# A change to a kernel

A Trainium2 kernel in raw Bass. Each change is traced through the code before it is run; then its result is given, and at the end why.

## The inputs

From the reference program:

~~~python
kernel_name = 'mk_metaformer_d2_conv_nhwc768_r4_8c67d3'
~~~

The reference program's inputs, by name, type and shape:

~~~text
x: float32 [1, 16, 16, 192]
L0_conv_w_qkv: float32 [192, 576]
L0_conv_b_qkv: float32 [576]
L0_conv_w_o: float32 [192, 192]
L0_conv_b_o: float32 [192]
L0_conv_rel_pos_h: float32 [31, 16]
L0_conv_rel_pos_w: float32 [31, 16]
L0_ffn_router_W: float32 [8, 192]
L0_ffn_gate_W_0: float32 [432, 192]
L0_ffn_gate_W_1: float32 [528, 192]
L0_ffn_gate_W_2: float32 [624, 192]
L0_ffn_gate_W_3: float32 [752, 192]
L0_ffn_gate_W_4: float32 [896, 192]
L0_ffn_gate_W_5: float32 [1088, 192]
L0_ffn_gate_W_6: float32 [1312, 192]
L0_ffn_gate_W_7: float32 [1584, 192]
L0_ffn_up_W_0: float32 [432, 192]
L0_ffn_up_W_1: float32 [528, 192]
L0_ffn_up_W_2: float32 [624, 192]
L0_ffn_up_W_3: float32 [752, 192]
L0_ffn_up_W_4: float32 [896, 192]
L0_ffn_up_W_5: float32 [1088, 192]
L0_ffn_up_W_6: float32 [1312, 192]
L0_ffn_up_W_7: float32 [1584, 192]
L0_ffn_down_W_0: float32 [192, 432]
L0_ffn_down_W_1: float32 [192, 528]
L0_ffn_down_W_2: float32 [192, 624]
L0_ffn_down_W_3: float32 [192, 752]
L0_ffn_down_W_4: float32 [192, 896]
L0_ffn_down_W_5: float32 [192, 1088]
L0_ffn_down_W_6: float32 [192, 1312]
L0_ffn_down_W_7: float32 [192, 1584]
L1_conv_qkv_w: float32 [576, 192]
L1_conv_qkv_b: float32 [576]
L1_conv_proj_w: float32 [192, 192]
L1_conv_proj_b: float32 [192]
L1_ffn_gate_w: float32 [8, 192]
L1_ffn_gate_b: float32 [8]
L1_ffn_w1: float32 [8, 768, 192]
L1_ffn_b1: float32 [8, 768]
L1_ffn_w2: float32 [8, 192, 768]
L1_ffn_b2: float32 [8, 192]
~~~

## The kernel

This version passes the check below. Parts that the changes do not touch are left out, as marked.

~~~python
from contextlib import ExitStack
import concourse.bass as bass
import numpy as np
from concourse import mybir
P = 128
F32 = mybir.dt.float32
F32R = mybir.dt.float32r
BF16 = mybir.dt.bfloat16
ALU = mybir.AluOpType
ACT = mybir.ActivationFunctionType
AX_X = mybir.AxisListType.X
TOK = 256
TT = TOK // P
# ... lines 14 to 19 stand in the diff
HB = P // SLOT
HG = HEADS // HB
QK = HG * P
SCALE = float(HD) ** -0.5
SLOTS = 96
PASSES = -(-TOK // SLOTS)
JOBS = 2 * TOK // SLOTS
RING = 4
DEPTH = 4
LAG = (2, 1)
TRING = 6
WEIGH_AFTER = (5, 9)
REL = 2 * GRID - 1
REL_W = GRID - 1 + P
E = 8
HID0 = [432, 528, 624, 752, 896, 1088, 1312, 1584]
HID1 = 4 * C
BANK = 512
TILES0 = [-(-h // P) for h in HID0]
SIZE0 = [3 * h + n * C for h, n in zip(HID0, TILES0)]
# ... lines 40 to 46 stand in the diff
C_QK = 3 * P + 4 + E
CONST_W = C_QK + 2 * 2 * HG
# ... lines 49 to 55 stand in the diff
            return ctx.enter_context(nc.sbuf_tensor(name, [P] + shape, dtype))
# ... lines 57 to 64 stand in the diff
        ident, upper = const[:, 0:P], const[:, P:2 * P]
        places = const[:, 2 * P:2 * P + SLOTS]
        small = const[:, 3 * P:C_QK]
        bias_qk = const[:, C_QK:CONST_W].rearrange("p (l g) -> p l g", l=2)
        ones = sb("ones", [P])
        ones_b = sb("ones_b", [P], BF16)
        upper_b = sb("upper_b", [P], BF16)
        table_of = sb("table_of", [1])
        onehot_r = sb("onehot_r", [TOK], F32R)
        bias1 = sb("bias1", [E * TILES1])
        bias2 = sb("bias2", [C])
        x = sb("x", [TT, C])
        xn = sb("xn", [TT, C + CL])
        xnT = sb("xnT", [2, TOK])
# ... lines 79 to 90 left out
        v1 = sb("v1", [TT, HEADS, SLOT])
        neg_max = sb("neg_max", [HEADS, TT])
        probs_room = carve(HB * TT * TOK)
        probs = probs_room.rearrange("p (h t k) -> p h t k", h=HB, t=TT)
# ... lines 95 to 100 left out
        o_tok = sb("o_tok", [TT, C])
        oT = sb("oT", [2, TOK])
        used[0] = 0
        chosen = parts[:].rearrange("p a g t -> p (a g t)")[:, 0:TT * E * SLOTS].rearrange("p (t e s) -> p t e s", t=TT, e=E)
        xn_parts = parts[:].rearrange("p a g t -> p (a g t)")[:, TT * E * SLOTS:TT * E * SLOTS + 2 * TT * (C + CL)]
        xn_hi, xn_lo = (a.rearrange("p (t c) -> p t c", t=TT) for a in (xn_parts[:, 0:TT * (C + CL)], xn_parts[:, TT * (C + CL):]))
# ... lines 107 to 114 left out
        def carve_w0(*shape):
            n = int(np.prod(shape))
            used_w0[0] += n
            names = "abc"[:len(shape)]
            return w0[:, used_w0[0] - n:used_w0[0]].rearrange(f"p ({' '.join(names)}) -> p {' '.join(names)}", **dict(zip(names, shape)))
        JOB_ROOMS = 2
# ... lines 121 to 136 left out
        job_chosen = parts[:].rearrange("p a g t -> p (a g t)")[:, TT * E * SLOTS + 2 * TT * (C + CL):][:, 0:JOBS * TT * SLOTS].rearrange(
# ... lines 138 to 143 left out
        acc = o_tok[:]
# ... lines 145 to 154 left out
        combT = oT[:, 0, :]
        bank = [ctx.enter_context(nc.psum_tensor(f"bank{i}", [P, BANK], F32)) for i in range(8)]
        x_landed, const_landed, par_landed, rel_landed = (sem(s) for s in ("x_landed", "const_landed", "par_landed", "rel_landed"))
        att_landed = [sem(f"att_landed{i}") for i in range(2)]
        rest_landed = sem("rest_landed")
# ... lines 160 to 165 left out
        xnT_psum, xnT_act, xnT_vec = sem("xnT_psum"), sem("xnT_act"), sem("xnT_vec")
# ... lines 167 to 173 left out
        o_psum, o_ready, oT_psum, oT_ready = sem("o_psum"), sem("o_ready"), sem("oT_psum"), sem("oT_ready")
        proj_psum, x_added, x_ready = sem("proj_psum"), sem("x_added"), sem("x_ready")
        router_sum_psum = sem("router_sum_psum")
# ... lines 177 to 258 left out
        def bias1_of(e, u, t):
            at = u * STEPS1 + t
            return bias1[:, e * TILES1 + at:e * TILES1 + at + 1] if e < E else job_bias[:, e - E, at:at + 1]
        def steps_of(layer, e):
            return range(first_step[layer][e], first_step[layer][e + 1])
        def turned_by_act(n):
            return n % 3 == 2
        def wait_probsT(eng, n):
            if turned_by_act(n):
                eng.wait_ge(probsT_act, (n + 1) // 3)
            else:
                eng.wait_ge(probsT_vec, n + 1 - (n + 1) // 3)
        block = ctx.enter_context(nc.Block())
        @block.sync
# ... lines 273 to 282 stand in the diff
            sp.dma_start(bias1[:], bias1_in).then_inc(bias_landed, 16)
            sp.dma_start(bias2[0:E, :], bias2_in).then_inc(bias_landed, 16)
# ... lines 285 to 292 stand in the diff
            def load_job(k):
                expert = sp.value_load(job_regs[0:1, 1 + k:2 + k], min_val=0, max_val=E - 1)
                if k >= JOB_ROOMS:
                    sp.wait_ge(main[1]["hidden_used"], first_step[1][E + k - JOB_ROOMS + 1])
                at = job_weights_at[k % JOB_ROOMS]
                sp.dma_start(w0[:, at:at + SIZE1], experts1[:, bass.ds(expert, 1), :].rearrange("p e c -> p (e c)")).then_inc(job_landed[k], 16)
            jobs(sp, load_job, lambda k: None)
            sp.wait_ge(x_ready, 4)
            sp.dma_start(out.rearrange("(t p) c -> p t c", p=P), x[:]).then_inc(out_landed, 16)
            sp.wait_ge(out_landed, 16)
        @block.gpsimd
        def _(pool):
            nc.gpsimd.memset(v1[:, :, :, HD:HD + 1], 1.0).then_inc(ones_set, 1)
            nc.gpsimd.memset(v1[:, :, :, HD + 1:SLOT], 0.0).then_inc(ones_set, 1)
            nc.gpsimd.memset(ones[:], 1.0).then_inc(ones_set, 1)
            pool.wait_ge(ones_set, 3)
            nc.gpsimd.memset(xe_lo[CL:P, :, 0, :], 0.0).then_inc(zeros_set, 1)
            pool.wait_ge(zeros_set, 1)
            nc.gpsimd.memset(xe_lo[0:CL, :, 1, :], 0.0).then_inc(zeros_set, 1)
            pool.wait_ge(zeros_set, 2)
            pool.wait_ge(const_landed, 16)
            for n in range(4):
                pool.wait_ge(stats_ready, n + 1)
                nc.gpsimd.tensor_tensor(rstd[:], var_eps[:], small[:, 0:1].to_broadcast([P, TT]), ALU.pow).then_inc(rstd_ready, 1)
                if n == 2:
                    pool.wait_ge(stats_redone, 1)
                    nc.gpsimd.tensor_tensor(rstd[:], var_eps[:], small[:, 0:1].to_broadcast([P, TT]), ALU.pow).then_inc(rstd_redone, 1)
                if n == 0:
                    pool.wait_ge(rel_landed, 32)
                    nc.gpsimd.tensor_copy(onehot_r[:], onehot[:]).then_inc(ones_set, 1)
                    nc.gpsimd.tensor_copy(ones_b[:], ones[:]).then_inc(ones_set, 1)
# ... lines 324 to 335 left out
                else:
# ... lines 337 to 339 left out
                    nc.gpsimd.tensor_tensor(xn_lo, xn[:], xn_hi.bitcast(F32), ALU.subtract).then_inc(xn_split, 1)
                    if layer == 0:
                        pool.wait_ge(xn_split, 1)
                        pool.wait_ge(xnT_psum, 2)
                        nc.gpsimd.tensor_tensor(acc, x[:], xn[:, :, 0:C], ALU.add).then_inc(acc_ready, 1)
                    pool.wait_ge(place_ready, layer + 1)
                    pool.wait_ge(gate_ready, layer + 1)
                    pool.wait_ge(probsT_psum, (layer + 1) * HEADS)
                    if layer == 1:
                        pool.wait_ge(xn_split, 2)
                        nc.gpsimd.memset(job_xe_lo, 0.0).then_inc(zeros_job, 1)
                        pool.wait_ge(zeros_job, 1)
                    for e in range(E):
                        for t in range(TT):
                            nc.gpsimd.tensor_scalar(weighted[:, t, e, :], places, place[:, t, e:e + 1], gate[:, t, e:e + 1],
                                                    ALU.is_equal, ALU.mult).then_inc(weighted_ready, 1)
        @block.scalar
# ... lines 357 to 365 stand in the diff
                act.wait_ge(o_psum, layer * HEADS + (g + 1) * HB)
                act.wait_ge(q_split, HG * (layer + 1))
                nc.scalar.copy(qT[:, g, :], bank[6 + g % 2][:, 0:TOK]).then_inc(o_copied, 1)
            def copy_weightedT(layer, pair):
                act.wait_ge(weightedT_psum, 4 * layer + pair + 1)
                nc.scalar.copy(weightedT[0:SLOTS, 2 * pair:2 * pair + 2].rearrange("p e t -> p (e t)"),
                               weightedT_bank(pair)[0:SLOTS, :]).then_inc(weightedT_act, 1)
            def stream(layer, sems, ns, main_layer=None):
                for n in ns:
                    e, t, m = steps_of_layer[layer][n]
                    if layer == 0:
                        act.wait_ge(sems["up_psum"], n + 1)
                        if n >= 2:
# ... lines 379 to 391 left out
            for layer in range(2):
# ... lines 393 to 400 left out
                if layer == 0:
                    act.wait_ge(rel_psum, 1)
                    for half in range(2):
                        rows = relT[:].rearrange("p g (r c) -> p r g c", c=GRID)[:, 8 * half:8 * half + 8]
                        nc.scalar.activation(rows, bank[5 + half][:, 0:HG * P].rearrange("p (r g c) -> p r g c", r=8, g=HG),
                                             ACT.Copy, scale=small[:, 1:2]).then_inc(rel_half, 1)
                for h in range(HEADS + 2):
                    if h < HEADS:
                        head = layer * HEADS + h
                        act.wait_ge(max_ready, head + 1)
                        if head >= HB:
                            act.wait_ge(probsT_psum, head - HB + 1)
# ... lines 413 to 416 left out
                        for t in range(TT):
                            nc.scalar.activation(probs[:, h % HB, t, :], bank[h % HB][:, t * TOK:(t + 1) * TOK], ACT.Exp,
                                                 bias=neg_max[:, h, t:t + 1]).then_inc(probs_ready, 1)
                    if h >= 2 and turned_by_act(layer * HEADS + h - 2):
                        head = layer * HEADS + h - 2
                        act.wait_ge(probsT_psum, head + 1)
                        if head % TRING >= TRING - 3:
                            act.wait_ge(k_split, HG * (layer + 1))
                            act.wait_ge(rel_split, HG)
                        if head >= TRING:
                            act.wait_ge(o_psum, head - TRING + 1)
                        nc.scalar.copy(probsT[:, head % TRING], bank[4 + head % 2][:]).then_inc(probsT_act, 1)
                    if h >= HB + 3 and (h - 3) % HB == 0:
# ... lines 430 to 438 stand in the diff
                    nc.scalar.activation(ex[:, t], logit[:, t], ACT.Exp, bias=neg_top[:, t:t + 1],
                                         accum_out=total[:, t:t + 1]).then_inc(exp_ready, 1)
                if layer == 0:
                    load_table(ACT.Silu)
                act.wait_ge(o_psum, (layer + 1) * HEADS)
                for batch in range(2):
                    act.wait_ge(xe_psum, 4 * layer + 2 * batch + 1)
                    nc.scalar.copy(xe_hi[:, 4 * batch:4 * batch + 4], bank[2 * batch][:, 0:4 * SLOTS].rearrange("p (e s) -> p e s", e=4)).then_inc(xe_act, 1)
                if layer == 1:
                    act.wait_ge(bias_landed, 32)
                if layer == 0:
                    most = largest_count(act)
# ... lines 451 to 459 left out
        def _(dve):
# ... lines 461 to 469 left out
            def norm(n):
                done = [0] * TT
                for t in range(TT):
                    if n % 2 == 1:
                        dve.wait_ge(x_added, TT * (n // 2) + t + 1)
                    if n == 2:
                        dve.wait_ge(moe_done, t + 1)
                    done[t] = tick(nc.vector.bn_stats(stats[:, t, :], x[:, t, :]))
                for t in range(TT):
                    dve.wait_ge(vec_step, done[t])
                    done[t] = tick(nc.vector.bn_aggr(mean_var[:, t, :], stats[:, t, :]))
                dve.wait_ge(vec_step, done[TT - 1])
# ... lines 482 to 488 stand in the diff
                                            ALU.subtract, ALU.mult).then_inc(xn_ready, 1)
                    if n % 2 == 1:
                        nc.vector.tensor_scalar(xn[:, t, C:C + CL], x[:, t, P:C], mean_var[:, t, 0:1], rstd[:, t:t + 1],
# ... lines 492 to 498 stand in the diff
                for t in range(TT):
                    dve.wait_ge(redo_step, t + 1)
                    nc.vector.bn_stats(stats[:, t, :], x[:, t, :]).then_inc(redo_step, 1)
                for t in range(TT):
                    dve.wait_ge(redo_step, TT + t + 1)
                    nc.vector.bn_aggr(mean_var[:, t, :], stats[:, t, :]).then_inc(redo_step, 1)
                dve.wait_ge(redo_step, 3 * TT)
                nc.vector.tensor_scalar(var_eps[:], mean_var[:, :, 1], LN_EPS[2], None, ALU.add).then_inc(stats_redone, 1)
                dve.wait_ge(rstd_redone, 1)
                for t in range(TT):
                    nc.vector.tensor_scalar(xn[:, t, 0:C], x[:, t, :], mean_var[:, t, 0:1], rstd[:, t:t + 1],
                                            ALU.subtract, ALU.mult).then_inc(xn_redone, 1)
            def attend(layer):
# ... lines 512 to 519 left out
                for g in range(HG):
# ... lines 521 to 524 left out
                    if g == 0:
                        dve.wait_ge(v_psum, layer + 1)
                        dve.wait_ge(par_landed, 16)
                        for t in range(TT):
                            nc.vector.tensor_tensor(v1[:, t, :, 0:HD], bank[4][:, t * C:(t + 1) * C].rearrange("p (h d) -> p h d", d=HD),
                                                    par[:, layer, B_V:B_V + C].rearrange("p (h d) -> p h d", d=HD), ALU.add).then_inc(v_ready, 1)
                if layer == 0:
                    dve.wait_ge(rel_psum, 2)
                    dve.wait_ge(rel_half, 2)
                    for g in range(HG):
                        for half, b in enumerate((7, 3)):
                            cols = relT[:, g, :].rearrange("p (r c) -> p c r", c=GRID)[:, 8 * half:8 * half + 8]
                            new = bank[b][:, 0:HG * P].rearrange("p (c g r) -> p c g r", c=8, g=HG)[:, :, g]
                            nc.vector.scalar_tensor_tensor(cols, new, small[:, 2:3], cols, ALU.mult, ALU.add).then_inc(rel_ready, 1)
                        dve.wait_ge(rel_ready, 2 * (g + 1))
                        nc.vector.tensor_copy(rel_hi[:, g], relT[:, g]).then_inc(rel_rounded, 1)
                for h in range(HEADS + 2):
                    if h < HEADS:
                        dve.wait_ge(scores_psum, layer * HEADS + h + 1)
                        nc.vector.tensor_reduce(neg_max[:, h, :], bank[h % HB][:].rearrange("p (t k) -> p t k", t=TT),
# ... lines 545 to 554 left out
                def normalise(part, heads):
                    dve.wait_ge(o_turned, 2 * layer + part + 1)
                    n = heads.stop - heads.start
                    for t in range(TT):
                        o = bank[t][:, 0:QK].rearrange("p (h d) -> p h d", d=SLOT)[:, heads]
                        step(nc.vector.reciprocal(o_sum[:, t, heads], o[:, :, HD]))
                        nc.vector.tensor_tensor(o_tok[:, t, HD * heads.start:HD * heads.stop].rearrange("p (h d) -> p h d", d=HD), o[:, :, 0:HD],
                                                o_sum[:, t, heads].unsqueeze(2).to_broadcast([P, n, HD]), ALU.mult).then_inc(o_ready, 1)
                normalise(0, slice(0, 2 * HB))
                dve.wait_ge(router_sum_psum, layer + 1)
                nc.vector.tensor_scalar(router_sum[:], bank[5][:, TT * E:(TT + 1) * E], -1.0, None, ALU.mult)
                normalise(1, slice(2 * HB, HEADS))
# ... lines 567 to 571 left out
            def round_xn(layer):
                dve.wait_ge(xn_ready, xn_count(2 * layer + 1))
                dve.wait_ge(scores_psum, (layer + 1) * HEADS)
                nc.vector.tensor_copy(xn_hi, xn[:]).then_inc(xn_rounded, 1)
            def route(layer):
                dve.wait_ge(logit_psum, layer + 1)
                done = [steps[0]] * TT
                def both(make):
# ... lines 580 to 582 left out
                both(lambda t: nc.vector.scalar_tensor_tensor(logit[:, t], router_sum[:], mean_var[:, t, 0:1], bank[5][:, t * E:(t + 1) * E],
                                                              ALU.mult, ALU.add))
                both(lambda t: nc.vector.scalar_tensor_tensor(logit[:, t], logit[:, t], rstd[:, t:t + 1], par[:, layer, B_GATE:B_GATE + E],
# ... lines 586 to 592 left out
                both(lambda t: nc.vector.tensor_scalar(gate[:, t], ex[:, t], total[:, t:t + 1], None, ALU.mult))
                rank = small[:, 4:4 + E]
                for k, values in enumerate((gate, tmp)):
                    both(lambda t: nc.vector.tensor_reduce(top[:, t:t + 1], values[:, t], AX_X, ALU.max))
                    both(lambda t: nc.vector.scalar_tensor_tensor(ranked[:, t], values[:, t], top[:, t:t + 1], rank, ALU.is_equal, ALU.mult))
                    both(lambda t: nc.vector.tensor_reduce(rank_top[:, t:t + 1], ranked[:, t], AX_X, ALU.max))
                    if k == 0:
                        both(lambda t: nc.vector.tensor_scalar(picks[:, t], ranked[:, t], rank_top[:, t:t + 1], None, ALU.is_equal))
                        both(lambda t: nc.vector.scalar_tensor_tensor(tmp[:, t], picks[:, t], -2.0, gate[:, t], ALU.mult, ALU.add))
# ... lines 602 to 606 left out
                if layer == 1:
# ... lines 608 to 610 left out
                    last = nc.vector.tensor_tensor(gate[:], gate[:], red[:, 5].unsqueeze(2).to_broadcast([P, TT, E]), ALU.mult)
# ... lines 612 to 664 left out
            def number_jobs():
# ... lines 666 to 668 left out
                step(nc.vector.tensor_tensor(job_is, places[:, 0:E].unsqueeze(1).to_broadcast([P, JOBS, E]),
                                             job_expert.unsqueeze(2).to_broadcast([P, JOBS, E]), ALU.is_equal))
# ... lines 671 to 674 left out
            def place_jobs():
                for values, result in ((place, job_place), (gate, job_gate)):
                    product = job_tmp[:, 0:TT * JOBS * E].rearrange("p (t j e) -> p t j e", t=TT, j=JOBS)
                    step(nc.vector.tensor_tensor(product, job_is.unsqueeze(1).to_broadcast([P, TT, JOBS, E]),
                                                 values[:].unsqueeze(2).to_broadcast([P, TT, JOBS, E]), ALU.mult))
                    step(nc.vector.tensor_reduce(result, product, AX_X, ALU.add))
                step(nc.vector.tensor_tensor(job_place, job_place, job_base.unsqueeze(1).to_broadcast([P, TT, JOBS]), ALU.subtract))
                product = job_tmp.rearrange("p (j t e) -> p j t e", j=JOBS, t=TILES1)
                step(nc.vector.tensor_tensor(product, job_is.unsqueeze(2).to_broadcast([P, JOBS, TILES1, E]),
                                             bias1[:].rearrange("p (e t) -> p t e", e=E).unsqueeze(1).to_broadcast([P, JOBS, TILES1, E]), ALU.mult))
# ... lines 685 to 690 left out
            def copy_tokens(done, tokens, new_hi, new_lo):
                hi, lo = tokens
                nc.vector.tensor_copy(hi, new_hi).then_inc(done, 1)
                for half in range(2):
                    rows = slice(CL * half, CL * (half + 1))
                    nc.vector.tensor_copy(lo[rows, half], new_lo[rows]).then_inc(done, 1)
# ... lines 697 to 718 left out
            def experts(layer):
                dve.wait_ge(scores_psum, (layer + 1) * HEADS)
                for batch in range(2):
                    some = slice(4 * batch, 4 * batch + 4)
                    for t in range(TT):
                        nc.vector.tensor_tensor(chosen[:, t, some], places.unsqueeze(1).to_broadcast([P, 4, SLOTS]),
                                                place[:, t, some].unsqueeze(2).to_broadcast([P, 4, SLOTS]), ALU.is_equal).then_inc(chosen_ready, 1)
# ... lines 726 to 728 left out
                for batch in range(2):
                    dve.wait_ge(xe_psum, 4 * layer + 2 * batch + 2)
                    for half in range(2):
                        rows = slice(CL * half, CL * (half + 1))
                        nc.vector.tensor_copy(xe_lo[rows, 4 * batch:4 * batch + 4, half, :],
# ... lines 734 to 772 left out
            for t in range(TT):
                nc.vector.tensor_tensor(x[:, t, :], x[:, t, :], bank[4][:, t * C:(t + 1) * C], ALU.add).then_inc(x_ready, 2)
        @block.tensor
        def _(pe):
            def keep_clock(n, b=3):
                pe.wait_ge(ones_set, 3)
                for _ in range(n):
                    nc.tensor.matmul(bank[b][:, 0:P], ones[:], ones[:], start=True, stop=True)
            def norm_T(n):
                if n % 2 == 0:
                    pe.wait_ge(xn_ready, xn_count(n))
                if n == 2:
                    pe.wait_ge(moe_done, TT)
# ... lines 786 to 807 stand in the diff
                pe.wait_ge(q_split, HG * layer + g + 1)
                pe.wait_ge(k_rounded, HG * layer + g + 1)
                pe.wait_ge(k_split, HG * layer + g + 1)
                if layer == 0:
                    pe.wait_ge(rel_split, g + 1)
                for h in heads:
                    if layer * HEADS + h >= HB:
                        pe.wait_ge(probs_ready, TT * (layer * HEADS + h - HB + 1))
                terms = [(q_parts, k_hi), (q_parts, k_lo)]
                if layer == 0:
                    terms += [(rel_hi, None), (rel_lo, None)]
                for t in range(TT):
                    for i, (left, right) in enumerate(terms):
                        for h in heads:
                            b = h % HB
                            rows = slice(SLOT * b, SLOT * (b + 1))
                            last = nc.tensor.matmul(bank[b][:, t * TOK:(t + 1) * TOK], left[rows, g, t * P:(t + 1) * P],
                                                    right[rows, g, :] if right is not None else onehot_r[rows, :],
                                                    start=i == 0, stop=i == len(terms) - 1, tile_position=(SLOT * b, 0))
                            if t == TT - 1 and i == len(terms) - 1:
                                last.then_inc(scores_psum, 1)
            def turn(layer, h):
# ... lines 830 to 833 left out
                for k in range(TT):
                    for t in range(TT):
                        at = k * TOK + t * P
                        last = nc.tensor.transpose(bank[4 + head % 2][:, at:at + P], probs[:, h % HB, t, k * P:(k + 1) * P], ident)
                last.then_inc(probsT_psum, 1)
            def weigh(layer, g):
                heads = range(layer * HEADS + g * HB, layer * HEADS + (g + 1) * HB)
                for head in heads[-3:]:
                    wait_probsT(pe, head)
                if g >= 2:
                    pe.wait_ge(o_copied, HG * layer + g - 1)
                for k in range(TT):
                    for b, head in enumerate(heads):
                        ins = nc.tensor.matmul(bank[6 + g % 2][SLOT * b:SLOT * (b + 1), 0:TOK], v1[:, k, g * HB + b, :],
                                               probsT[:, head % TRING, k, :], start=k == 0, stop=k == TT - 1,
                                               tile_position=(0, SLOT * b))
# ... lines 850 to 865 stand in the diff
                if layer == 0:
                    pe.wait_ge(rel_landed, 32)
                    pe.wait_ge(q_ready, HG)
                    for axis, banks in enumerate(((5, 6), (7, 3))):
                        order = "p g (r c) -> p r g c" if axis == 0 else "p g (r c) -> p c g r"
                        lines = qT[:].rearrange(order, c=GRID)
                        for i in range(GRID):
                            if (axis, i) == (1, GRID // 2):
                                pe.wait_ge(q_rounded, HG)
                            window = rel_t[:, axis, GRID - 1 - i:GRID - 1 - i + P]
                            at = (i % 8) * HG * GRID
                            last = nc.tensor.matmul(bank[banks[i // 8]][:, at:at + HG * GRID], window, lines[:, i],
                                                    start=True, stop=True)
# ... lines 879 to 886 left out
                    pe.wait_ge(rel_ready, 2 * HG)
                scores(layer, 1)
                pe.wait_ge(v_ready, TT * (layer + 1))
                for h in range(HEADS):
                    if h % 2 == 0 and 0 < h and h + 2 < HEADS:
                        scores(layer, h // 2 + 1)
                    turn(layer, h)
                    if h in WEIGH_AFTER:
                        weigh(layer, WEIGH_AFTER.index(h))
                pe.wait_ge(o_copied, HG * layer + 2)
                for t in range(TT):
                    for g in range(2):
# ... lines 899 to 910 stand in the diff
                    last = nc.tensor.transpose(bank[t][:, 2 * P:3 * P], qT[:, 2, t * P:(t + 1) * P], ident)
# ... lines 912 to 926 stand in the diff
                for t in range(TT):
                    last = project_tokens(bank[5][:, t * E:(t + 1) * E], t, slice(W_ROUTER, W_ROUTER + E))
                last.then_inc(logit_psum, 1)
                keep_clock(KEEP_ROUTE)
            def places_of(layer):
                pe.wait_ge(picked, TT * (layer + 1))
                pe.wait_ge(ones_set, 6)
                both = mask[:].rearrange("p t e -> p (t e)")
                nc.tensor.matmul(bank[4][:, 0:TT * E], upper_b[:], both, start=True, stop=False, skip_group_check=True)
                nc.tensor.matmul(bank[4][:, E:2 * E], ones_b[:], mask[:, 0], start=False, stop=True, skip_group_check=True)
                for t in range(TT):
                    last = nc.tensor.matmul(bank[4][:, 2 * E:3 * E], ones_b[:], mask[:, t], start=False, stop=t == TT - 1,
                                            skip_group_check=True)
                last.then_inc(place_psum, 1)
                keep_clock(KEEP_PLACE)
            def gather(out_ap, c, tokens, ready=None):
                for i, part in enumerate((xn_hi, xn_lo)):
                    for t in range(TT):
                        if ready is not None and i == 0:
                            pe.wait_ge(chosen_ready, ready + t + 1)
                        last = nc.tensor.matmul(out_ap, part[:, t, c * P:(c + 1) * P], tokens(t),
                                                start=i == 0 and t == 0, stop=i == 1 and t == TT - 1)
                return last
            def first_products(layer, n, tokens, begin):
                e, t, m = steps_of_layer[layer][n]
                hi, lo = tokens
                if layer == 0:
                    long, short = (t * P, HID0[e] + t * P), 2 * HID0[e] + t * P
# ... lines 955 to 965 stand in the diff
                    pe.wait_ge(sems["y_ready"], e - 1)
                wait_hidden(pe, layer, sems, n)
                for u in range(layer + 1):
                    at = 3 * HID0[e] + t * C if layer == 0 else HID1 + HID1 // 2 + (t + u * STEPS1) * C
                    ins = nc.tensor.matmul(y_bank(e)[0:SLOTS, 0:C], hidden[0:m, n % RING, u], w0[0:m, begin + at:begin + at + C],
                                           start=t == 0 and u == 0, stop=n + 1 == first_step[layer][e + 1] and u == layer)
                ins.then_inc(sems["hidden_used"], 1)
            def combine(layer, sems, e, turned, first, last):
                pe.wait_ge(sems["y_ready"], e + 1)
                for t in range(TT):
                    ins = nc.tensor.matmul(bank[4][:, t * C:(t + 1) * C], turned[0:SLOTS, t * P:(t + 1) * P], y_out[0:SLOTS, e % 2, :],
                                           start=first and t == 0, stop=last, skip_group_check=True)
                ins.then_inc(sems["combined"], 1)
            def turn_weighted(layer, pair):
                for e in (2 * pair, 2 * pair + 1):
                    pe.wait_ge(weighted_ready, TT * (E * layer + e + 1))
                    for t in range(TT):
                        at = (e % 2) * TOK + t * P
                        last = nc.tensor.transpose(weightedT_bank(pair)[0:SLOTS, at:at + P], weighted[:, t, e, :], ident)
                last.then_inc(weightedT_psum, 1)
            def experts(layer):
# ... lines 987 to 992 left out
                if layer == 1:
                    pe.wait_ge(gate_ready, 2)
                    for t in range(TT):
                        last = nc.tensor.transpose(bank[5][0:E, P + t * P:P + (t + 1) * P], gate[:, t, :], ident)
                    last.then_inc(combT_psum, 1)
                sems, lag = main[layer], LAG[layer]
                begin = OFF0 if layer == 0 else [e * SIZE1 for e in range(E)]
                landed = (e0_landed, e1_landed)[layer]
                for n in main_steps[layer]:
# ... lines 1002 to 1011 left out
                    if n == lag:
                        pe.wait_ge(place_ready, layer + 1)
                        pe.wait_ge(counts_ready, layer + 1)
                        if layer == 1:
                            pe.wait_ge(combT_ready, 1)
                            pe.wait_ge(bias_landed, 32)
                            for i in range(TT):
                                nc.tensor.matmul(bank[4][:, i * C:(i + 1) * C], combT[0:E, i * P:(i + 1) * P], bias2[0:E, :],
                                                 start=i == 0, stop=False, skip_group_check=True)
                    if (e, t) == (1, 0):
                        pe.wait_ge(weightedT_act, 2 * layer + 1)
                    first_products(layer, n, tokens_of(e), begin[e]).then_inc(sems["up_psum"], 1)
                    if n >= lag:
                        down(layer, sems, n - lag, begin[steps_of_layer[layer][n - lag][0]])
# ... lines 1026 to 1038 left out
                for n in main_steps[layer][-lag:]:
                    down(layer, sems, n, begin[E - 1])
# ... lines 1041 to 1051 left out
            def extra(i, e):
# ... lines 1053 to 1056 left out
                for t in range(TT):
                    last = nc.tensor.transpose(bank[7][0:SLOTS, t * P:(t + 1) * P], weighted[:, t, 0, :], ident)
# ... lines 1059 to 1073 left out
            def gather_job(k):
# ... lines 1075 to 1079 left out
                for t in range(TT):
                    last = nc.tensor.transpose(bank[7][0:SLOTS, TOK + t * P:TOK + (t + 1) * P], job_weighted[:, k, t], ident)
# ... lines 1082 to 1084 left out
            def job(k):
                sems, ns = main[1], steps_of(1, E + k)
                begin = job_weights_at[k % JOB_ROOMS]
# ... lines 1088 to 1091 left out
                for n in ns:
                    wait_hidden(pe, 1, sems, n - DEPTH)
                    first_products(1, n, tokens_of(E + k), begin).then_inc(sems["up_psum"], 1)
                    if n - LAG[1] in ns:
                        down(1, sems, n - LAG[1], begin)
                combine_last(E + k - 1)
                for n in ns[-LAG[1]:]:
                    down(1, sems, n, begin)
            def second_layer():
# ... lines 1101 to 1103 left out
                router(1)
                places_of(1)
                experts(1)
            keep_clock(KEEP_START)
            pe.wait_ge(const_landed, 16)
            norm_T(0)
            attend(0)
            norm_T(1)
            router(0)
            places_of(0)
            experts(0)
def lay_out(inputs):
    f = {k: np.asarray(v) for k, v in inputs.items()}
    def heads_apart(w):
        w = w.reshape(w.shape[0], HEADS, 1, HD)
# ... lines 1119 to 1125 stand in the diff
    def apart_bias(b_qkv):
        return heads_apart(b_qkv[None, 0:2 * C].reshape(2, C)).reshape(2 * HG, P).T
    w = np.stack([
        layer_weights(f["L0_conv_w_qkv"], f["L0_conv_w_o"], f["L0_ffn_router_W"].T),
        layer_weights(f["L1_conv_qkv_w"].T, f["L1_conv_proj_w"].T, f["L1_ffn_gate_w"].T)])
    no_bias = np.zeros((E,), np.float32)
    params = np.stack([layer_params(f["L0_conv_b_qkv"], f["L0_conv_b_o"], no_bias),
                       layer_params(f["L1_conv_qkv_b"], f["L1_conv_proj_b"], f["L1_ffn_gate_b"])], axis=1)
    rel = np.zeros((HB, SLOT, 2, REL_W), np.float32)
    for axis, name in enumerate(("L0_conv_rel_pos_h", "L0_conv_rel_pos_w")):
        for b in range(HB):
            at = SLOT * b + GRID * axis
            rel[b, 0:HD, axis, at:at + REL] = f[name][::-1].T
    key = np.arange(TOK)
    slot = np.arange(P) % SLOT
    onehot = np.where(slot[:, None] < GRID, key // GRID == slot[:, None], key % GRID == slot[:, None] - GRID)
    ranks = np.broadcast_to(np.arange(E, 0, -1), (P, E))
    masks = np.stack([slot < GRID, slot >= GRID, -1.0 * (slot >= GRID)], axis=1)
    numbers = np.arange(P)
    const = np.concatenate([np.eye(P), numbers[:, None] < numbers, np.broadcast_to(numbers + 1, (P, P)),
                            np.full((P, 1), -0.5), masks, ranks, apart_bias(f["L0_conv_b_qkv"]), apart_bias(f["L1_conv_qkv_b"]),
                            onehot], axis=1).astype(np.float32)
    blocks = []
    for e in range(E):
        gate, up, down = f[f"L0_ffn_gate_W_{e}"].T, f[f"L0_ffn_up_W_{e}"].T, f[f"L0_ffn_down_W_{e}"].T
        down = np.pad(down, ((0, TILES0[e] * P - HID0[e]), (0, 0))).reshape(TILES0[e], P, C)
        blocks += [gate[0:P], up[0:P], np.concatenate([gate[P:C], up[P:C]]), down.transpose(1, 0, 2).reshape(P, -1)]
    experts0 = np.concatenate(blocks, axis=1)
    w1 = f["L1_ffn_w1"].transpose(2, 0, 1)
    lo = w1[P:C].reshape(CL, E, 2, HID1 // 2).transpose(2, 0, 1, 3).reshape(P, E, HID1 // 2)
# ... lines 1156 to 1162 stand in the diff
    return {k: np.ascontiguousarray(v, dtype=np.float32) for k, v in arrays.items()}
def kernel(**inputs):
    import concourse.bacc as bacc
    from concourse.bass_utils import run_bass_kernel_spmd
    nc = bacc.Bacc("TRN2", target_bir_lowering=False, num_devices=1)
    arrays = lay_out(inputs)
    args = [nc.dram_tensor(f"{name}_dram", a.shape, F32, kind="ExternalInput").ap() for name, a in arrays.items()]
    out = nc.dram_tensor("out_dram", (TOK, C), F32, kind="ExternalOutput").ap()
    metaformer_kernel(nc, *args, out)
    result = run_bass_kernel_spmd(nc, [{f"{name}_dram": a for name, a in arrays.items()}], core_ids=[0])
    return result.results[0]["out_dram"].reshape(1, GRID, GRID, C)
~~~

## The check

Each version is built for the chip and then run in the instruction-level simulator with its race detector on. The run must end, and the outputs must be finite and agree with the reference within bounds. A version can fail by a data race, a semaphore race, a deadlock, NaN or inf, wrong values, a read of memory that it has not written, or a refusal by the build. The simulator fills memory that was never written with NaN and refuses most reads of bytes that still belong to an earlier tile. The race detector takes semaphore waits and drains, with what follows from them, as order. Queue order serves between TensorE's matmuls and transposes, except in the row-tile case below; on another engine it does not order a compute instruction's write after an earlier compute instruction's read, whatever the distance. It also counts as data races, when nothing orders them, two engines on one PSUM bank and 32-partition quadrant, reads included; two matmuls from different row tiles of one tiling mode into one bank and quadrant; and two Pool instructions in which different Q7 cores both read or both write the same 16 partitions, the cores being counted from each operand's start partition. A wait on an engine's compute instruction covers its earlier compute instructions. Most reads of SBUF or PSUM bytes last written under another tensor's name are refused, padding included.

## Change 1, to the kernel above

~~~diff
--- before.py
+++ after.py
@@ -14,6 +14,7 @@
 GRID = 16
 C = 192
 CL = C - P
+CH = C // 2
 HEADS = 12
 HD = C // HEADS
 SLOT = 32
@@ -40,7 +41,7 @@
 OFF0 = [sum(SIZE0[:e]) for e in range(E + 1)]
 TILES1 = HID1 // P
 SIZE1 = HID1 + HID1 // 2 + TILES1 * C
-W_QK, W_V, W_OUT, W_ROUTER = 0, 2 * QK, 2 * QK + C, 2 * QK + 2 * C
+W_Q, W_K, W_V, W_OUT, W_ROUTER = 0, QK, 2 * QK, 2 * QK + C, 2 * QK + 2 * C
 W_END = W_ROUTER + E
 B_V, B_O, B_GATE = 0, C, 2 * C
 B_END = B_GATE + E
@@ -49,7 +50,7 @@
 SCRATCH = HG * TOK * 3 + (HB + TRING - 3) * TT * TOK
 KEEP_START, KEEP_SCORES, KEEP_ROUTE, KEEP_PLACE, KEEP_NORM = 12, (10, 7), 15, 3, 16
 LN_EPS = [1e-6, 1e-5, 1e-6, 1e-5]
-def metaformer_kernel(nc, x_in, weights_hi, weights_lo, params, rel_in, const_in, experts0, experts1,
+def metaformer_kernel(nc, x_in, weights, params, rel_in, const_in, experts0, experts1,
                       bias1_in, bias2_in, out):
     with ExitStack() as ctx:
         def sb(name, shape, dtype=F32):
@@ -57,8 +58,7 @@
         def sem(name):
             return ctx.enter_context(nc.semaphore(name))
         w0 = sb("w0", [OFF0[E]])
-        att_hi = sb("att_hi", [W_END])
-        att_lo = sb("att_lo", [W_END])
+        att = sb("att", [2, W_END])
         par = sb("par", [2, B_END])
         rel_t = sb("rel_t", [2, REL_W])
         const = sb("const", [CONST_W])
@@ -273,10 +273,8 @@
         def _(sp):
             sp.dma_start(x[:], x_in.rearrange("(t p) c -> p t c", p=P)).then_inc(x_landed, 16)
             sp.dma_start(const[:], const_in[:, 0:CONST_W]).then_inc(const_landed, 16)
-            sp.dma_start(att_hi[:, 0:W_V], weights_hi[0][:, 0:W_V]).then_inc(att_landed[0], 16)
-            sp.dma_start(att_lo[0:CL, 0:W_V], weights_lo[0][:, 0:W_V]).then_inc(att_landed[0], 16)
-            sp.dma_start(att_hi[:, W_V:W_END], weights_hi[0][:, W_V:W_END]).then_inc(rest_landed, 16)
-            sp.dma_start(att_lo[0:CL, W_V:W_END], weights_lo[0][:, W_V:W_END]).then_inc(rest_landed, 16)
+            sp.dma_start(att[0:CH, :, 0:W_V], weights[0][:, :, 0:W_V]).then_inc(att_landed[0], 16)
+            sp.dma_start(att[0:CH, :, W_V:W_END], weights[0][:, :, W_V:W_END]).then_inc(rest_landed, 16)
             sp.dma_start(par[:], params).then_inc(par_landed, 16)
             sp.dma_start(rel_t[:], rel_in).then_inc(rel_landed, 16)
             sp.dma_start(onehot[:], const_in[:, CONST_W:CONST_W + TOK]).then_inc(rel_landed, 16)
@@ -285,8 +283,7 @@
             for e in range(E):
                 sp.dma_start(w0[:, OFF0[e]:OFF0[e + 1]], experts0[:, OFF0[e]:OFF0[e + 1]]).then_inc(e0_landed[e], 16)
             sp.wait_ge(logit_psum, 1)
-            sp.dma_start(att_hi[:], weights_hi[1]).then_inc(att_landed[1], 16)
-            sp.dma_start(att_lo[0:CL, :], weights_lo[1]).then_inc(att_landed[1], 16)
+            sp.dma_start(att[0:CH], weights[1]).then_inc(att_landed[1], 16)
             sp.wait_ge(q_psum, 2)
             for e in range(E):
                 sp.dma_start(w0[:, e * SIZE1:(e + 1) * SIZE1], experts1[:, e]).then_inc(e1_landed[e], 16)
@@ -357,9 +354,9 @@
         def _(act):
             def norm_T(n):
                 act.wait_ge(xnT_psum, n + 1)
-                nc.scalar.copy(xnT[:, 0, :], bank[6][:, 0:TOK]).then_inc(xnT_act, 1)
+                nc.scalar.copy(xnT[0:CH, 0, :], bank[6][0:CH, 0:TOK]).then_inc(xnT_act, 1)
                 if n == 2:
-                    nc.scalar.copy(xnT[0:CL, 1, :], bank[7][0:CL, 0:TOK]).then_inc(xnT_vec, 1)
+                    nc.scalar.copy(xnT[0:CH, 1, :], bank[7][0:CH, 0:TOK]).then_inc(xnT_vec, 1)
             def load_table(func):
                 nc.scalar.activation(table_of[0:1, :], ones[0:1, 0:1], func)
             def copy_o(layer, g):
@@ -430,9 +427,9 @@
                         copy_o(layer, (h - 3) // HB - 1)
                 copy_o(layer, HG - 1)
                 act.wait_ge(oT_psum, 2 * layer + 1)
-                nc.scalar.copy(oT[:, 0, :], bank[7][:, 0:TOK]).then_inc(oT_ready, 1)
+                nc.scalar.copy(oT[0:CH, 0, :], bank[7][0:CH, 0:TOK]).then_inc(oT_ready, 1)
                 act.wait_ge(oT_psum, 2 * layer + 2)
-                nc.scalar.copy(oT[0:CL, 1, :], bank[2][0:CL, 0:TOK]).then_inc(oT_ready, 1)
+                nc.scalar.copy(oT[0:CH, 1, :], bank[2][0:CH, 0:TOK]).then_inc(oT_ready, 1)
                 norm_T(2 * layer + 1)
                 for t in range(TT):
                     act.wait_ge(logit_ready, TT * layer + t + 1)
@@ -482,7 +479,7 @@
                 nc.vector.tensor_scalar(var_eps[:], mean_var[:, :, 1], LN_EPS[n], None, ALU.add).then_inc(stats_ready, 1)
                 if n % 2 == 1:
                     dve.wait_ge(xnT_psum, n + 1)
-                    nc.vector.tensor_copy(xnT[0:CL, 1, :], bank[7][0:CL, 0:TOK]).then_inc(xnT_vec, 1)
+                    nc.vector.tensor_copy(xnT[0:CH, 1, :], bank[7][0:CH, 0:TOK]).then_inc(xnT_vec, 1)
                 dve.wait_ge(rstd_ready, n + 1)
                 for t in range(TT):
                     nc.vector.tensor_scalar(xn[:, t, 0:C], x[:, t, :], mean_var[:, t, 0:1], rstd[:, t:t + 1],
@@ -492,7 +489,7 @@
                                                 ALU.subtract, ALU.mult).then_inc(xn_ready, 1)
                 if n == 0:
                     dve.wait_ge(xnT_psum, n + 1)
-                    nc.vector.tensor_copy(xnT[0:CL, 1, :], bank[7][0:CL, 0:TOK]).then_inc(xnT_vec, 1)
+                    nc.vector.tensor_copy(xnT[0:CH, 1, :], bank[7][0:CH, 0:TOK]).then_inc(xnT_vec, 1)
             def redo_norm():
                 for t in range(TT):
                     nc.vector.tensor_tensor(x[:, t, :], acc[:, t], bank[4][:, t * C:(t + 1) * C], ALU.add).then_inc(redo_step, 1)
@@ -786,22 +783,24 @@
                 for t in range(TT):
                     cols = slice(t * P, (t + 1) * P)
                     if n % 2 == 0:
-                        nc.tensor.transpose(bank[6][:, cols], xn[:, t, 0:P], ident)
-                        last = nc.tensor.transpose(bank[7][0:CL, cols], xn[:, t, P:C], ident)
+                        nc.tensor.transpose(bank[6][0:CH, cols], xn[:, t, 0:CH], ident)
+                        last = nc.tensor.transpose(bank[7][0:CH, cols], xn[:, t, CH:C], ident)
                     else:
                         pe.wait_ge(x_added, TT * (n // 2) + t + 1)
-                        nc.tensor.transpose(bank[6][:, cols], x[:, t, 0:P], ident)
-                        last = nc.tensor.transpose(bank[7][0:CL, cols], x[:, t, P:C], ident)
+                        nc.tensor.transpose(bank[6][0:CH, cols], x[:, t, 0:CH], ident)
+                        last = nc.tensor.transpose(bank[7][0:CH, cols], x[:, t, CH:C], ident)
                 last.then_inc(xnT_psum, 1)
                 pe.wait_ge(xnT_act, n + 1)
                 pe.wait_ge(xnT_vec, n + 1)
-            def project(out_ap, cols):
-                nc.tensor.matmul(out_ap, att_hi[:, cols], xnT[:, 0, :], start=True, stop=False)
-                return nc.tensor.matmul(out_ap, att_lo[0:CL, cols], xnT[0:CL, 1, :], start=False, stop=True)
+            def project(out_ap, at):
+                for half in range(2):
+                    last = nc.tensor.matmul(out_ap, att[0:CH, half, at:at + P], xnT[0:CH, half, :], start=half == 0, stop=half == 1)
+                return last
             def project_tokens(out_ap, t, cols):
-                tok = slice(t * P, (t + 1) * P)
-                nc.tensor.matmul(out_ap, xnT[:, 0, tok], att_hi[:, cols], start=True, stop=False)
-                return nc.tensor.matmul(out_ap, xnT[0:CL, 1, tok], att_lo[0:CL, cols], start=False, stop=True)
+                for half in range(2):
+                    last = nc.tensor.matmul(out_ap, xnT[0:CH, half, t * P:(t + 1) * P], att[0:CH, half, cols],
+                                            start=half == 0, stop=half == 1)
+                return last
             def scores(layer, pair):
                 heads = (2 * pair, 2 * pair + 1)
                 g = heads[0] // HB
@@ -850,16 +849,16 @@
                         if k == TT - 1:
                             ins.then_inc(o_psum, 1)
             def attend(layer):
-                pe.wait_ge(att_landed[layer], 32)
+                pe.wait_ge(att_landed[layer], 16)
                 for g in range(HG):
                     last = project(bank[g // 2][:, (g % 2) * TOK:(g % 2 + 1) * TOK],
-                                   slice(W_QK + QK + g * P, W_QK + QK + (g + 1) * P))
+                                   W_K + g * P)
                 last.then_inc(k_psum, 1)
                 for g in range(HG):
-                    last = project(bank[2 + g // 2][:, (g % 2) * TOK:(g % 2 + 1) * TOK], slice(W_QK + g * P, W_QK + (g + 1) * P))
+                    last = project(bank[2 + g // 2][:, (g % 2) * TOK:(g % 2 + 1) * TOK], W_Q + g * P)
                 last.then_inc(q_psum, 1)
                 if layer == 0:
-                    pe.wait_ge(rest_landed, 32)
+                    pe.wait_ge(rest_landed, 16)
                 for t in range(TT):
                     last = project_tokens(bank[4][:, t * C:(t + 1) * C], t, slice(W_V, W_V + C))
                 last.then_inc(v_psum, 1)
@@ -899,12 +898,13 @@
                         last = nc.tensor.transpose(bank[t][:, g * P:(g + 1) * P], qT[:, g, t * P:(t + 1) * P], ident)
                 last.then_inc(o_turned, 1)
                 weigh(layer, HG - 1)
-                nc.tensor.matmul(bank[5][:, TT * E:(TT + 1) * E], ones[:], att_hi[:, W_ROUTER:W_ROUTER + E], start=True, stop=False)
-                nc.tensor.matmul(bank[5][:, TT * E:(TT + 1) * E], ones[0:CL, :], att_lo[0:CL, W_ROUTER:W_ROUTER + E],
-                                 start=False, stop=True).then_inc(router_sum_psum, 1)
+                for half in range(2):
+                    last = nc.tensor.matmul(bank[5][:, TT * E:(TT + 1) * E], ones[0:CH, :], att[0:CH, half, W_ROUTER:W_ROUTER + E],
+                                            start=half == 0, stop=half == 1)
+                last.then_inc(router_sum_psum, 1)
                 pe.wait_ge(o_ready, TT * (2 * layer + 1))
                 for t in range(TT):
-                    last = nc.tensor.transpose(bank[7][:, t * P:(t + 1) * P], o_tok[:, t, 0:P], ident)
+                    last = nc.tensor.transpose(bank[7][0:CH, t * P:(t + 1) * P], o_tok[:, t, 0:CH], ident)
                 last.then_inc(oT_psum, 1)
                 pe.wait_ge(o_copied, HG * (layer + 1))
                 for t in range(TT):
@@ -912,15 +912,15 @@
                 last.then_inc(o_turned, 1)
                 pe.wait_ge(oT_ready, 2 * layer + 1)
                 for t in range(TT):
-                    nc.tensor.matmul(bank[4][:, t * C:(t + 1) * C], oT[:, 0, t * P:(t + 1) * P], att_hi[:, W_OUT:W_OUT + C],
+                    nc.tensor.matmul(bank[4][:, t * C:(t + 1) * C], oT[0:CH, 0, t * P:(t + 1) * P], att[0:CH, 0, W_OUT:W_OUT + C],
                                      start=t == 0, stop=False, skip_group_check=True)
                 pe.wait_ge(o_ready, TT * (2 * layer + 2))
                 for t in range(TT):
-                    last = nc.tensor.transpose(bank[2][0:CL, t * P:(t + 1) * P], o_tok[:, t, P:C], ident)
+                    last = nc.tensor.transpose(bank[2][0:CH, t * P:(t + 1) * P], o_tok[:, t, CH:C], ident)
                 last.then_inc(oT_psum, 1)
                 pe.wait_ge(oT_ready, 2 * layer + 2)
                 for t in range(TT):
-                    last = nc.tensor.matmul(bank[4][:, t * C:(t + 1) * C], oT[0:CL, 1, t * P:(t + 1) * P], att_lo[0:CL, W_OUT:W_OUT + C],
+                    last = nc.tensor.matmul(bank[4][:, t * C:(t + 1) * C], oT[0:CH, 1, t * P:(t + 1) * P], att[0:CH, 1, W_OUT:W_OUT + C],
                                             start=False, stop=True, skip_group_check=True)
                 last.then_inc(proj_psum, 1)
             def router(layer):
@@ -955,11 +955,12 @@
                 else:
                     long, short = (t * P, (STEPS1 + t) * P), HID1 + t * P
                 tile = up_bank(n)[0:m]
-                for u in range(2):
-                    nc.tensor.matmul(tile[:, u], w0[:, begin + long[u]:begin + long[u] + m], hi, start=u == 0, stop=False,
-                                     skip_group_check=True)
-                return nc.tensor.matmul(tile.rearrange("p u s -> p (u s)"), w0[:, begin + short:begin + short + m],
-                                        lo.rearrange("p u s -> p (u s)"), start=False, stop=True, skip_group_check=True)
+                nc.tensor.matmul(tile[:, 0], w0[:, begin + long[0]:begin + long[0] + m], hi, start=True, stop=False,
+                                 skip_group_check=True)
+                nc.tensor.matmul(tile.rearrange("p u s -> p (u s)"), w0[:, begin + short:begin + short + m],
+                                 lo.rearrange("p u s -> p (u s)"), start=False, stop=False, skip_group_check=True)
+                return nc.tensor.matmul(tile[:, 1], w0[:, begin + long[1]:begin + long[1] + m], hi, start=False, stop=True,
+                                        skip_group_check=True)
             def down(layer, sems, n, begin):
                 e, t, m = steps_of_layer[layer][n]
                 if t == 0 and e >= 2:
@@ -1119,7 +1120,8 @@
         return np.concatenate([w, w], axis=2).reshape(w.shape[0], QK)
     def layer_weights(qkv, w_out, router):
         q, k, v = qkv[:, 0:C], qkv[:, C:2 * C], qkv[:, 2 * C:3 * C]
-        return np.concatenate([heads_apart(q), heads_apart(k), v, w_out, router], axis=1)
+        both = np.concatenate([heads_apart(q), heads_apart(k), v, w_out, router], axis=1)
+        return both.reshape(2, CH, W_END).transpose(1, 0, 2)
     def layer_params(b_qkv, b_out, b_gate):
         rows = np.concatenate([b_qkv[2 * C:3 * C], b_out, b_gate])
         return np.broadcast_to(rows, (P, rows.size))
@@ -1156,7 +1158,7 @@
     w2 = f["L1_ffn_w2"].transpose(0, 2, 1).reshape(E, TILES1, P, C).transpose(2, 0, 1, 3).reshape(P, E, TILES1 * C)
     experts1 = np.concatenate([w1[0:P], lo, w2], axis=2)
     arrays = {
-        "x": f["x"].reshape(TOK, C), "weights_hi": w[:, 0:P], "weights_lo": w[:, P:C], "params": params,
+        "x": f["x"].reshape(TOK, C), "weights": w, "params": params,
         "rel": rel.reshape(P, 2, REL_W), "const": const, "experts0": experts0, "experts1": experts1,
         "bias1": f["L1_ffn_b1"].reshape(E * TILES1, P).T, "bias2": f["L1_ffn_b2"],
     }
~~~

### Trace

1. The hunks in order.
 - Constants: `CH = C // 2` = 96; `W_QK` becomes `W_Q = 0`, `W_K = QK` = 384; the other offsets are unchanged.
 - Signature: one `weights` replaces `weights_hi` and `weights_lo`.
 - SBUF: `att [2, W_END]` replaces `att_hi` and `att_lo`.
 - SP: three DMAs replace six, on `att_landed[0]`, `rest_landed`, `att_landed[1]`.
 - ACT: `xnT` copies from banks 6 and 7, and `oT` copies from banks 7 and 2, now use rows 0:96.
 - DVE: `xnT` half 1 copies from bank 7 use rows 0:96.
 - PE: `norm_T`, `project`, `project_tokens`, the `attend` waits, the router sum in bank 5, the `o_tok` transposes and the output projection in bank 4 use two halves of 96.
 - PE `first_products`: the `lo` matmul moves between the two `hi` ones.
 - Host: `layer_weights` is reshaped and `arrays` has one weights entry.

2. Host layout. `both` has rows C = 192 and columns 384 + 384 + 192 + 192 + 8 = 1160. `W_END` = 2·384 + 2·192 + 8 = 1160. `reshape(2, CH, W_END).transpose(1, 0, 2)` puts row 96·half + r at [r, half]. Stacked, the array is (2, 96, 2, 1160), so `weights[0][:, :, 0:W_V]` is (96, 2, 768) against `att[0:CH, :, 0:W_V]` of the same shape. The dict order x, weights, params, rel, const, experts0, experts1, bias1, bias2 equals the signature order. SBUF holds 2·1160 floats as before, so there is no growth.

3. Semaphore counts. Each DMA adds 16. `att_landed[0]` now gets one DMA, and `pe.wait_ge(att_landed[layer], 16)` matches; layer 1 also gets one. `rest_landed` gets one and the wait is 16. With a single DMA per semaphore, 16 means that everything landed, as the Trainium skill's DMA page states. Could a left-out line still wait for 32? No printed line does; nothing more can be said of the hidden ones.

4. Overwrite of `att` for layer 1. SP waits `logit_psum, 1`, incremented by the last `project_tokens` of `router(0)`. The other layer 0 readers (q, k, v, router sum, output projection) are earlier PE instructions, and matmuls complete in program order by the TensorE page. The write into `att[0:CH]` follows them all. PE reads it again first in `attend(1)`, after `att_landed[1]`.

5. Unwritten rows. Rows 96:128 of `att`, `xnT` and `oT` may now stay unwritten. Every printed read of `att` is `att[0:CH, ...]`; of `xnT`, `xnT[0:CH, ...]`; of `oT`, `oT[0:CH, ...]` or `combT[0:E, ...]`. Rows 64:96 of half 1, formerly unused, are written by `xnT[0:CH, 1, :]` (DVE for n = 0, 1, 3 and ACT for n = 2) and by `oT[0:CH, 1, :]` (ACT). No printed NaN source remains.

6. `norm_T`, n = 0. PE transposes `xn[:, 0, 0:96]` and `xn[:, 0, 96:192]` into columns 0:128 of banks 6 and 7, then t = 1 into 128:256. The input is [128, 96], the output [96, 128] starting at partition 0; `turn_weighted` uses this same shape with SLOTS = 96. `last` increments `xnT_psum` after all four. ACT copies half 0 and DVE half 1; PE waits `xnT_act` 1 and `xnT_vec` 1. For n = 1 and n = 3 the source is `x` after `x_added`. For n = 2 ACT supplies both increments. Counts stay n + 1.

7. Does quadrant 2 of bank 7, newly written by `norm_T`, meet another engine? In n = 1 the earlier accesses of bank 7 by other engines are DVE's copy in `norm(0)`, covered by `xnT_vec`, DVE's reads for `relT`, over 128 rows and covered by `rel_ready`, the `copy_o` of g = 1, over 128 rows and covered by `o_copied`, and the `oT` copy, covered by `oT_ready`. For n = 2 PE waits `moe_done, TT`; the printed uses of bank 7 in `extra` and `gather_job` are rows 0:96, which include quadrants 0 and 1 that `norm_T` already wrote. A reader of quadrant 2 alone is not printed for that bank. Before n = 3 the same `oT_ready` waits stand.

8. Output projection. `normalise(0, slice(0, 8))` writes `o_tok` columns 0:128 and `normalise(1, slice(8, 12))` columns 128:192. Does the shifted boundary read too early? The first transposes take 0:96, inside 0:128, after `o_ready` TT·(2·layer+1). The second take 96:192, which spans both parts, after TT·(2·layer+2). Both are covered. Weight rows pair: half 0 with `att[0:CH, 0, W_OUT...]`, half 1 with index 1.

9. Banks there. Bank 7 transposes shrink from 128 to 96 rows. Bank 2 grows from 64 to 96 rows; its latest earlier readers are the ACT Exp and DVE reduce of scores, both over full rows, so waits that order quadrants 0 and 1 order quadrant 2. The ACT copy finishes before `oT_ready` releases PE to go on to the xe gather. The open group is in bank 4, so the transposes' clearing of written bits in bank 2 cannot hurt it. Bank 4: t = 0 starts, t = 1 overwrites cleared bits, and the second half accumulates onto both.

10. `project` and router. k, g = 0: `att[0:96, half, 384:512]` with `xnT[0:96, half, :]`, into [128, 256]; g = 2 reads 640:768, ending at `W_V`. q, g = 2 reads 256:384. Each pair is start then stop, consecutive, so a start on a bank's other half clears only bits of finished groups. The router sum over `ones[0:CH]` and both halves sums all 192 rows. K = 96 starts at partition 0, like `turned[0:SLOTS]` in `combine`; no second row tile enters these banks beside them.

11. `first_products`. The new order is: `tile[:, 0]` with start=True, `lo` over both u with start=False, `tile[:, 1]` with start=False. Could `lo` add to stale data at u = 1? The PSUM page states that `first_mm` clears the whole 2 KiB bank over the written quadrants and that a later write adds where a bit is set and overwrites where it is clear, element by element. So u = 0 accumulates, u = 1 is overwritten with `lo`, and then `hi` adds to u = 1. All three use the same m rows, so a partial quadrant (m = 48 for e = 0, t = 3) is consistent. The page warns about two open groups in one bank; the passing version also had one start per tile, so no second start falls between the three.

12. Does `lo` now run before its data is ready? The function has no wait between the three matmuls, in either order, so whatever waits precede the call covered `hi` and `lo` alike before the first. The exact waits of lines 1002 to 1011 are left out. The returned instruction is still the last of the three, and `.then_inc(sems["up_psum"], 1)` marks completion of all, since PE completes in order. First, middle and last n do the same.

13. Values. The sums over 192 rows are only reassociated from 128 + 64 to 96 + 96, in fp32. The expert path keeps `xn[:, t, C:C + CL]` and its 128/64 split with matching `w0` blocks. A routing choice could flip only on a near tie.

14. Weighing. The riskiest new access is the mixed `lo` matmul of step 11, closed by `start=True` on `tile[:, 0]` with per-element accumulate. Next is the o_tok boundary, closed by `pe.wait_ge(o_ready, TT * (2 * layer + 2))`. No fault follows from the printed lines; the forecast is a pass, with the residual risk in left-out readers of bank 7 and of the old names.

Verdict before the run: it passes the check (chance of passing: 89 in 100).

### Result

The version passed the check.

## Why change 1 passed

A near version was refused by the build:

~~~text
AssertionError: matmul: the stationary operand (lhsT) lowers to [[1552, 96], [16, 4], [0, 2], [1, 16]], which must be a [K, M] pattern with exactly one free dimension (got 4 dims including the partition dim); slice or rearrange lhsT so its free dims merge (the compiler back end: "RHS AP can only have one free dimension")
  line 772, in metaformer_kernel: @block.tensor
  line 1112, in _: attend(0)
  line 855, in attend: last = project(bank[g // 2][:, (g % 2) * TOK:(g % 2 + 1) * TOK],
  line 798, in project: last = nc.tensor.matmul(out_ap, apart, xnT[0:CH, half, :], start=half == 0, stop=half == 1)
~~~

From that version to this one:

~~~diff
--- before.py
+++ after.py
@@ -42,5 +42,5 @@
 TILES1 = HID1 // P
 SIZE1 = HID1 + HID1 // 2 + TILES1 * C
-W_Q, W_K, W_V, W_OUT, W_ROUTER = 0, C, 2 * C, 3 * C, 4 * C
+W_Q, W_K, W_V, W_OUT, W_ROUTER = 0, QK, 2 * QK, 2 * QK + C, 2 * QK + 2 * C
 W_END = W_ROUTER + E
 B_V, B_O, B_GATE = 0, C, 2 * C
@@ -795,6 +795,5 @@
             def project(out_ap, at):
                 for half in range(2):
-                    apart = att[0:CH, half, at:at + HB * HD].rearrange("p (h d) -> p h d", d=HD).unsqueeze(2).to_broadcast([CH, HB, SLOT // HD, HD])
-                    last = nc.tensor.matmul(out_ap, apart, xnT[0:CH, half, :], start=half == 0, stop=half == 1)
+                    last = nc.tensor.matmul(out_ap, att[0:CH, half, at:at + P], xnT[0:CH, half, :], start=half == 0, stop=half == 1)
                 return last
             def project_tokens(out_ap, t, cols):
@@ -854,8 +853,8 @@
                 for g in range(HG):
                     last = project(bank[g // 2][:, (g % 2) * TOK:(g % 2 + 1) * TOK],
-                                   W_K + g * HB * HD)
+                                   W_K + g * P)
                 last.then_inc(k_psum, 1)
                 for g in range(HG):
-                    last = project(bank[2 + g // 2][:, (g % 2) * TOK:(g % 2 + 1) * TOK], W_Q + g * HB * HD)
+                    last = project(bank[2 + g // 2][:, (g % 2) * TOK:(g % 2 + 1) * TOK], W_Q + g * P)
                 last.then_inc(q_psum, 1)
                 if layer == 0:
@@ -1121,5 +1120,7 @@
         return np.concatenate([w, w], axis=2).reshape(w.shape[0], QK)
     def layer_weights(qkv, w_out, router):
-        return np.concatenate([qkv, w_out, router], axis=1).reshape(2, CH, W_END).transpose(1, 0, 2)
+        q, k, v = qkv[:, 0:C], qkv[:, C:2 * C], qkv[:, 2 * C:3 * C]
+        both = np.concatenate([heads_apart(q), heads_apart(k), v, w_out, router], axis=1)
+        return both.reshape(2, CH, W_END).transpose(1, 0, 2)
     def layer_params(b_qkv, b_out, b_gate):
         rows = np.concatenate([b_qkv[2 * C:3 * C], b_out, b_gate])
~~~

The weakest place was the stationary operand of `project`. The passing version writes `att[0:CH, half, at:at + P]`: 96 partitions and one run of 128 elements, so one free dimension. Each call stays inside its block: k with g = 2 reads 640:768, ending at `W_V`, and q with g = 2 reads 256:384. The doubling of each head is done on the host, by `heads_apart(q), heads_apart(k)` in `layer_weights`.

The near version kept the weights narrow (`W_K` = `C`, row length 2·776 = 1552, the first step in the message) and doubled heads by `.unsqueeze(2).to_broadcast([CH, HB, SLOT // HD, HD])`. That gives `[16, 4], [0, 2], [1, 16]`: three free dimensions, which the step of 0 keeps from merging. The build refused it at `project(bank[g // 2]...`, called from `attend(0)`. The deciding rule comes from the message: lhsT must be a [K, M] pattern with exactly one free dimension.

The reordered `first_products` holds for another reason, which the PSUM page supports: `start=True` on `tile[:, 0]` clears the bits of the whole bank over the written quadrants, so `lo` adds at u = 0 and overwrites at u = 1, and the last `hi` adds.

On a chip. No chip run of this version is shown, and a pass in the simulator leaves that open.

The trace in hindsight. The forecast was right. Step 10 decided the weight path: it counted 384:512, 640:768 and 256:384 as plain slices, which is the property that the near version lacked, though the one-free-dimension rule was not named. Step 11 closed the other risk, the moved `lo` matmul. For the inputs run and the paths they took, the result settles the doubts in step 3 about a left-out wait for 32, in step 7 about left-out readers of bank 7, in step 12 about the waits before `first_products`, and the near-tie routing doubt of step 13. Steps 3, 7 and 12 rested partly on left-out lines and said so.

To carry over. When a matmul's stationary weights are repacked, write out lhsT as step and count pairs and check that its free dimensions merge into one; a broadcast with step 0 inside it does not merge, while copies laid out on the host do.
